# A change to a kernel

A Trainium2 kernel in raw Bass. Each change is traced through the code before it is run; then its result is given, and at the end why.

## The inputs

From the reference program:

~~~python
kernel_name = 'mk_gnn_preln_d2_gnn_r8_99d4df'
~~~

The reference program's inputs, by name, type and shape:

~~~text
x: float32 [6250, 256]
src: int32 [206250]
dst: int32 [206250]
edge_type_8: int32 [206250]
L0_gnn_weight: float32 [8, 256, 256]
L0_gnn_bias: float32 [256]
L1_gnn_W: float32 [256, 256]
L1_gnn_b: float32 [256]
~~~

## The kernel

This version passes the check below. Parts that the changes do not touch are left out, as marked.

~~~python
import concourse.bass as bass
from concourse import mybir
from contextlib import ExitStack
P = 128
LOT = 3
WIN = 16
HALF = 64
LOTS = 11
SUB = 8
SPAN = 4
PAIR = 2
PAD_DST = 30000.0
PAD_NEXT = 31000.0
FAR = 64.0
# ... lines 15 to 21 left out
HOTS = 5
AHEAD = 4
NBANK = 3
NHOT = 6
WRAP = 3
# ... lines 27 to 33 stand in the diff
NOUT = 4
PROJECT_AT = (3, 7)
class Dims:
    def __init__(self, n, e, d, rel):
        self.n, self.e, self.d, self.rel = n, e, d, rel
        self.nb = d // P
        self.cps = LOT * LOTS
# ... lines 41 to 44 left out
        self.ncol = self.kt * P * LOT
        self.cols = self.segs * self.cps + LOT
        self.tg = GATHERED
        self.td = self.tiles - self.tg
# ... lines 49 to 54 stand in the diff
        self.last_rows = n - (P * (self.tiles - 1) - HALF)
def ahead(value):
    return not isinstance(value, int) or value > 0
def program(nc, x, src, dst, etype, w0, b0, w1, b1, out):
    f32, bf16, i32, i16 = mybir.dt.float32, mybir.dt.bfloat16, mybir.dt.int32, mybir.dt.int16
    ALU, ACT, AX = mybir.AluOpType, mybir.ActivationFunctionType, mybir.AxisListType
    D = Dims(x.shape[0], src.shape[0], x.shape[1], w0.shape[0])
    N, E, DF, R, NB, KT, T = D.n, D.e, D.d, D.rel, D.nb, D.kt, D.tiles
    DF3 = 3 * DF
    LIM = 2 * P - WIN
    table0 = nc.dram_tensor("table0", (T * P, DF), f32).ap()
# ... lines 66 to 72 stand in the diff
        def sb(name, shape, dt, ctx=whole):
            return ctx.enter_context(nc.sbuf_tensor(name, shape, dt))
        def sem(name, ctx=whole):
            return ctx.enter_context(nc.semaphore(name))
        ident = sb("ident", [P, P], f32)
        identb = sb("identb", [P, P], bf16)
        ones = sb("ones", [P, P], bf16)
        iota = sb("iota", [P, R * WIN], bf16)
        iota4 = sb("iota4", [P, P, SPAN], bf16)
        LE = LOT * P
        eps = sb("eps", [P, 1], f32)
# ... lines 84 to 91 stand in the diff
        n_inside = sb("n_inside", [1, 1], i32)
        offr = sb("offr", [1, D.segs, 12], i32)
        dinv = sb("dinv", [P, T], f32)
        ps_slot = whole.enter_context(nc.psum_tensor("ps_slot", [P, 6, 512], f32))
        ps_proj = whole.enter_context(nc.psum_tensor("ps_proj", [P, 512], f32))
        ps_aux = whole.enter_context(nc.psum_tensor("ps_aux", [P, 512], f32))
        with ExitStack() as pro:
# ... lines 99 to 113 left out
            ef = [ef012[:, i, :, :] for i in range(3)] + [sb("ef3", [P, KT, LE], f32, pro)[:, :, :]]
            inw, top = ef[3], ef[0].bitcast(i32)
            KC = KT * LOT
            ends = sb("ends", [P, 2, KC], f32, pro)
# ... lines 118 to 126 stand in the diff
            onec = sb("onec", [P, 1], f32, pro)
            chunk_id = sb("chunk_id", [P, KT], i32, pro)
            seg_i = sb("seg_i", [P, KT], i32, pro)
# ... lines 130 to 136 stand in the diff
            nb = sb("nb", [P, T], f32, pro)
            full = E // (P * LE)
# ... lines 139 to 188 left out
            def _(eng):
# ... lines 190 to 202 left out
                eng.wait_ge(S["const"], 8)
                def store_records():
# ... lines 205 to 211 stand in the diff
                    eng.activation(rs[:, a:b], mv[:, a:b, 1], ACT.Sqrt, bias=eps[:, :]).then_inc(S["sd"], 1)
                def first(li):
                    eng.wait_ge(S["nbias"], li + 1)
                    a, b = XL[li]
                    for t in range(a, b):
                        last = eng.activation(xres[:, t, :], xres[:, t, :], ACT.Relu, scale=rs[:, t:t + 1], bias=nb[:, t:t + 1])
                    last.then_inc(S["h32"], 1)
                def copy_weights(r):
                    eng.wait_ge(S["wtp"], r + 1)
                    eng.activation(w0t[:, r, :, :].rearrange("p b o -> p (b o)"), ps_slot[:, (n_edge + r) % 6, 0:NB * DF], ACT.Copy).then_inc(S["wcp"], 1)
# ... lines 222 to 253 left out
            def _(eng):
# ... lines 255 to 260 left out
                eng.iota(chunk_id[:, :], [[P, KT]], base=0, channel_multiplier=1).then_inc(S["const"], 1)
                eng.memset(ident[:, :], 0.0).then_inc(S["cnst0"], 1)
                eng.memset(identb[:, :], 0.0).then_inc(S["cnst0"], 1)
                eng.wait_ge(S["cnst0"], 2)
                for m in (ident, identb):
                    eng.affine_select(out=m[:, :], in_=m[:, :], compare_op=ALU.not_equal, fill=1.0, base=0,
                                      pattern=[[-1, P]], channel_multiplier=1).then_inc(S["const"], 1)
                eng.iota(iota[:, :], [[1, R * WIN]], base=0, channel_multiplier=0,
                         allow_small_or_imprecise_dtypes=True).then_inc(S["const"], 1)
                eng.iota(iota4[:, :, :], [[1, P], [0, SPAN]], base=-HALF, channel_multiplier=0,
                         allow_small_or_imprecise_dtypes=True).then_inc(S["const"], 1)
                eng.memset(ones[:, :], 1.0).then_inc(S["const"], 1)
                eng.memset(onec[:, :], 1.0)
# ... lines 274 to 283 stand in the diff
                eng.memset(unsorted[:, :, LE - 1:LE], 0.0)
                eng.wait_ge(S["ends"], 1)
                eng.tensor_tensor(unsorted[:, :, 0:LE - 1], ef[3][:, :, 0:LE - 1], ef[3][:, :, 1:LE], ALU.subtract).then_inc(S["unsorted"], 1)
            @block.vector
            def _(eng):
                seg_f, base, rel, orig = (small[:, i, :] for i in range(4))
# ... lines 290 to 320 left out
                def stats(li):
# ... lines 322 to 324 left out
                    for t in range(a, b):
                        last = eng.bn_stats(st6[:, t, :], xres[:, t, :])
# ... lines 327 to 398 left out
                    check_part(n)
                eng.wait_ge(S["cntp"], 1)
# ... lines 401 to 408 stand in the diff
                eng.wait_ge(S["const"], 8)
                eng.wait_ge(S["edge"], 1)
                n = 0
                for a in (0, 1):
                    for k in range(KT):
                        if ahead(n - 5):
                            eng.wait_ge(S["acp"], n - 5)
                        for q in range(LOT):
                            last = eng.transpose(ps_slot[:, n % 6, q * P:(q + 1) * P], ef[a][:, k, q * P:(q + 1) * P], ident[:, :])
                        last.then_inc(S["etp"], 1)
# ... lines 419 to 424 left out
                for r in range(R):
# ... lines 426 to 431 left out
                    for ib in range(NB):
                        for ob in range(NB):
                            last = eng.transpose(ps_slot[:, (n + r) % 6, ib * DF + ob * P:ib * DF + (ob + 1) * P],
                                                 wld[:, r, ob, ib * P:(ib + 1) * P], ident[:, :])
                    last.then_inc(S["wtp"], 1)
                eng.wait_ge(S["below"], KC)
# ... lines 438 to 445 stand in the diff
                eng.wait_ge(S["inw"], 1)
                eng.matmul(ps_aux[0:1, 0:1], cnt_in[:, :], onec[:, :], start=True, stop=True).then_inc(S["cntp"], 1)
        def shared(layer):
            return dict(table=(table0, table1)[layer], table1=table1, out=out, idxT=idxT, ident=ident,
# ... lines 450 to 452 left out
        with nc.If(inside == E):
            both_layers(nc, D, dict(table0=table0, table1=table1, x=x, x1_d=x1_d, out=out, idxT=idxT, key=keyT,
                                    records=records, firstx=firstx, startp=startp, offr=offr, iota=iota, iota4=iota4, ident=ident,
                                    identb=identb, ones=ones, w0t=w0t, w1s=w1s, bias0=bias0, bias1=bias1,
                                    dinv=dinv, ps_slot=ps_slot, ps_proj=ps_proj, ps_aux=ps_aux))
# ... lines 458 to 460 left out
def finishing(nc, D, layer, V, ctx, path):
# ... lines 462 to 464 left out
    R = D.rel if first else 1
    NB, DF, DF3, T = D.nb, D.d, 3 * D.d, D.tiles
    xres, ps_proj, dinv = V.get("xres"), V["ps_proj"], V["dinv"]
    def sb(name, shape, dt):
        return ctx.enter_context(nc.sbuf_tensor(f"{name}_{path}{layer}", shape, dt))
    def sem(name):
        return ctx.enter_context(nc.semaphore(f"{path}{layer}_{name}"))
# ... lines 472 to 474 left out
    v2 = sb("v2", [P, 2], f32)
    r2 = sb("r2", [P, 2], f32)
    ab = sb("ab", [P, 2], f32)
    x1 = sb("x1", [P, DF], f32)
    h32 = sb("h32", [P, DF], f32)
    r1 = sb("r1", [P, DF], f32) if first else None
# ... lines 481 to 487 left out
    s_x1 = sem("x1")
    E = {k: sem("e_" + k) for k in ("stat", "agg", "cnt", "v2", "sd", "r2", "a", "ab", "h32", "hi", "r1",
                                    "mid", "lo", "st", "y", "z", "o", "self_mm", "deg", "xin")}
    def tile_io(eng, t, n=None):
# ... lines 492 to 527 left out
    def finish_dve(eng, t, n=None):
# ... lines 529 to 541 left out
            eng.tensor_scalar(v2[:, 0:1], mv[:, 1:2], 1e-5, None, ALU.add).then_inc(E["v2"], 1)
# ... lines 543 to 548 left out
            eng.scalar_tensor_tensor(ab[:, 1:2], mv[:, 0:1], -1.0, ab[:, 0:1], ALU.mult, ALU.mult).then_inc(E["ab"], 1)
            eng.wait_ge(E["h32"], t + 1)
            eng.wait_ge(E["hi"], t + 1)
            eng.tensor_tensor(r1[:, :], h32[:, :], hs[:, 0:DF], ALU.subtract).then_inc(E["r1"], 1)
            eng.wait_ge(E["r1"], t + 1)
            eng.wait_ge(E["mid"], t + 1)
            eng.tensor_tensor(hs[:, 2 * DF:DF3], r1[:, :], hs[:, DF:2 * DF], ALU.subtract).then_inc(E["lo"], 1)
# ... lines 556 to 572 left out
    def project(eng, t, part, act_share=True):
# ... lines 574 to 579 left out
        if first:
            if part == 0:
                eng.matmul(ps_proj[:, 0:DF], V["onef"][:, :], V["bias0"][:, :], start=True, stop=False)
            for r in range(part * R // 2, (part + 1) * R // 2):
                for b in range(NB):
                    last = eng.matmul(ps_proj[:, 0:DF], tile_in[:, b, r, :], V["w0t"][:, r, b, :], start=False,
                                      stop=(r == R - 1 and b == NB - 1))
        else:
            last = eng.matmul(ps_proj[:, 0:DF], tile_in[:, part, 0, :], V["w1s"][:, part, :],
                              start=(part == 0), stop=(part == 1))
        if part == 1:
            last.then_inc(s_proj, 1)
    return dict(tile_in=tile_in, hs=hs, E=E, s_proj=s_proj, s_x1=s_x1, s_cpv=s_cpv, s_cpa=s_cpa, s_mark=s_mark,
                tile_io=tile_io, finish_act=finish_act, finish_dve=finish_dve, scale=scale, leaky=leaky, residual=residual, project=project)
class Plan:
    def __init__(self, D):
        self.nlot = D.segs * LOTS
        self.tlot = D.tg * LOTS
        self.lots = self.nlot + self.tlot
        self.tail = self.nlot + SEAM
        last_window = D.nsub * 5 // 11
        self.counts_end = FIRST_WIN + last_window + LEAD + 4
        self.win = {}
# ... lines 603 to 614 stand in the diff
            self.turn_at[due - 14 if b else 10] = b
        self.turn_win = {}
        for n, b in self.turn_at.items():
            self.turn_win[b] = min(w for m, ws in self.win.items() if m + LEAD > n for w in ws)
# ... lines 619 to 624 left out
        self.self_tiles = {-1 - i: ab for i, ab in enumerate(own)}
        selfs = {(g, a // BATCH) for g, (a, _) in self.self_tiles.items()}
        started = set()
        pe, n, half = 0.0, 0, 0
# ... lines 629 to 635 stand in the diff
                pe += 0.6
            limit = (n + 1) * PACE + (3.0 if n < self.nlot else 0.0)
            while (half or todo or selfs) and pe + 1.6 <= limit and len(self.pieces.get(n, ())) < (2 if n < self.tail + self.tlot else 4):
# ... lines 639 to 669 left out
        self.before = [max([j for j in range(i) if self.bank[j] == self.bank[i]], default=None) for i in range(len(order))]
# ... lines 671 to 680 left out
    def choose(self, D, n, todo, selfs, counted, stored):
# ... lines 682 to 686 left out
        now = self.stash[-1][0] if self.stash else 0
        return min(ready, key=lambda u: (n >= self.tail and not 0 <= u[0] < EARLY_GROUPS, u[1] != now, u[1], u[0]))
# ... lines 689 to 692 left out
def both_layers(nc, D, V):
# ... lines 694 to 700 stand in the diff
    NW = D.nw
    HW = P // HALVES
    HSUB = HW // SUB
    GC = GROUP * P
    PL = Plan(D)
# ... lines 706 to 711 stand in the diff
    NCLOSE = len(close_bank)
    with ExitStack() as ctx:
        def sb(name, shape, dt):
            return ctx.enter_context(nc.sbuf_tensor(f"{name}_f", shape, dt))
        def sem(name):
            return ctx.enter_context(nc.semaphore(f"f_{name}"))
        acc = sb("acc", [P, NQ, (WRAP + 1) * P], f32)
        rows = sb("rows", [P, RING0 * LOT * DF], f32)
        rows0 = rows[:, :].rearrange("p (k c d) -> p k c d", c=LOT, d=DF)
        rows1 = rows[:, :].bitcast(bf16)[:, 0:RING1 * LOT * DF3].rearrange("p (k c d) -> p k c d", c=LOT, d=DF3)
        onehot = sb("onehot", [P, HOTS, LOT, W], f32)
# ... lines 723 to 731 stand in the diff
        r1 = sb("r1", [P, DF], f32)
# ... lines 733 to 735 left out
        v2 = sb("v2", [P, 2], f32)
# ... lines 737 to 749 stand in the diff
        hots = sb("hots", [P, NHOT * SPAN * (MW + P)], bf16)
        hot_m = hots[:, 0:NHOT * SPAN * MW].rearrange("p (a s m) -> p a s m", s=SPAN, m=MW)
        hot_lo = hots[:, NHOT * SPAN * MW:].rearrange("p (a l s) -> p a l s", l=P, s=SPAN)
        staging = sb("staging", [P, 2, T, HW], bf16)
        abuf = sb("abuf", [P, 2, GROUP * HALVES, BATCH * HW], bf16)
        stash = sb("stash", [P, 2, BATCH, DF3], bf16)
        sums_e = sb("sums_e", [P, NB, EARLY_GROUPS * GC], f32)
# ... lines 757 to 762 stand in the diff
        xin, zz, yy, hh = (spare[:, a * DF:b * DF].rearrange("p (a d) -> p a d", d=DF)
# ... lines 764 to 766 left out
        s_iota = sem("iota")
# ... lines 768 to 770 left out
        s_rows1 = [sem(f"rows_second{k}") for k in range(RING1)]
# ... lines 772 to 778 stand in the diff
        s_proj = sem("projected")
        s_look = sem("looked")
        s_less = sem("less")
        s_off = sem("offsets")
        s_rec = sem("records")
        s_hi = sem("key_parts")
        s_kw = sem("keys")
# ... lines 786 to 794 left out
        s_dn = sem("dense")
# ... lines 796 to 802 stand in the diff
        s_y = sem("y")
# ... lines 804 to 809 left out
        def ring_before(s):
            if s == 0:
                return 0
# ... lines 813 to 818 stand in the diff
        def tiles_stored(t):
# ... lines 820 to 846 left out
        def chain_slots(t):
            base = (t + 1) * LOTS + 9 if t < T - 2 else PL.nlot + 1 + 2 * (t - (T - 2))
# ... lines 849 to 856 left out
        def _(eng):
# ... lines 858 to 866 stand in the diff
                for i in range(SPAN):
                    eng.indirect_dma_start(recs[:, i * 2 * P:(i + 1) * 2 * P], None, V["records"],
                                           bass.IndirectOffsetOnAxis(ap=record[:, i:i + 1], axis=0)).then_inc(s_rec, 16)
            for n in range(PL.nlot):
# ... lines 871 to 875 left out
                if n >= RING0:
                    eng.wait_ge(s_pe, n - RING0 + 1)
                for c in range(LOT):
                    eng.indirect_dma_start(rows0[:, k, c, :], None, V["table0"],
                                           bass.IndirectOffsetOnAxis(ap=idxT[:, n * LOT + c:n * LOT + c + 1], axis=0)).then_inc(s_rows[k], 16)
# ... lines 881 to 889 left out
        def _(eng):
# ... lines 891 to 922 left out
            def load_x1(k):
                t = PL.order[k]
                if k >= NOUT:
# ... lines 926 to 935 stand in the diff
                if t == 0:
                    eng.dma_start(V["out"][0:HALF, :], zz[HALF:P, k % NOUT, :]).then_inc(s_o[k % NOUT], 16)
                elif t == T - 1:
                    eng.dma_start(V["out"][D.n - D.last_rows:D.n, :], zz[0:D.last_rows, k % NOUT, :]).then_inc(s_o[k % NOUT], 16)
                else:
                    eng.dma_start(V["out"][t * P - HALF:(t + 1) * P - HALF, :], zz[:, k % NOUT, :]).then_inc(s_o[k % NOUT], 16)
# ... lines 942 to 944 left out
            for n in range(PL.slots + 4):
                if n < PL.nlot and n % LOTS == 0:
# ... lines 947 to 952 stand in the diff
                while loaded_u < len(PL.units) and PL.first_slot[loaded_u] <= n + 3 and BATCH * (PL.units[loaded_u][1] + 1) <= stored:
# ... lines 954 to 969 left out
        def _(eng):
            def wrap(s):
                eng.wait_ge(s_acc, s * LOTS)
                eng.activation(acc[:, :, 0:P], acc[:, :, WRAP * P:(WRAP + 1) * P], ACT.Copy).then_inc(s_ring, 1)
            def clear(a, done):
# ... lines 975 to 981 stand in the diff
                if w % HSUB == 0 and h >= 2:
                    eng.wait_ge(s_cw[h % 2], 16 * (h // 2))
                eng.wait_ge(s_cnt, w + 1)
                eng.activation(staging[:, h % 2, :, (w % HSUB) * SUB:(w % HSUB + 1) * SUB],
                               count_bank(w)[:, 0:SPAN * MW].rearrange("p (d t) -> p t d", t=T), ACT.Copy).then_inc(s_ev, 1)
            def copy_keys(b):
# ... lines 988 to 990 left out
                for i, to in enumerate((key_e, lo_e)):
                    eng.activation(to[:, b % 2, :, :].rearrange("p w s -> p s w"),
                                   turned(b)[:, i * SPAN * P:(i + 1) * SPAN * P].rearrange("p (s w) -> p s w", s=SPAN), ACT.Copy).then_inc(s_ke, 1)
# ... lines 994 to 1011 left out
            def build_gap(n):
                if n >= 2:
                    eng.wait_ge(s_oh, n - 1)
                for c in range(LOT):
                    last = eng.activation(gap[:, n % 2, c, :], iota[:, :], ACT.Abs, scale=-1.0, bias=V["key"][:, n * LOT + c:n * LOT + c + 1])
# ... lines 1017 to 1052 left out
                if n in STAGE_C:
                    stage_c(STAGE_C[n])
# ... lines 1055 to 1076 stand in the diff
            def starts(s):
                return values(V["offr"][0:1, s, 0:LOTS], LIM, "the window starts are clamped to 0..LIM when they are computed")
            def accumulate(n, off, adds):
                s, j = divmod(n if n < PL.nlot else n - PL.nlot, LOTS)
                eng.wait_ge(s_pe, n + 1)
                if n > 0:
                    eng.wait_ge(s_acc, n)
# ... lines 1084 to 1091 left out
                else:
                    home, cols, a = sums_g, NB, s * P
                    eng.wait_ge(s_da, adds)
# ... lines 1095 to 1108 stand in the diff
                if t >= 2:
                    eng.wait_ge(s_st[t % 2], 32 * (t // 2))
# ... lines 1111 to 1117 stand in the diff
                eng.wait_ge(E["agg"], t + 1)
                eng.tensor_scalar(v2[:, 0:1], mv[:, 1:2], 1e-5, None, ALU.add).then_inc(E["v2"], 1)
            def stage_b(t):
                eng.wait_ge(E["sd"], t + 1)
                eng.reciprocal(r2[:, :], r2[:, :]).then_inc(E["r2"], 1)
                eng.wait_ge(E["r2"], t + 1)
                eng.tensor_scalar(dinv[:, t:t + 1], r2[:, 1:2], 1.0, None, ALU.mult)
                eng.tensor_tensor(ab[:, 0:1], r2[:, 0:1], r2[:, 1:2], ALU.mult).then_inc(E["a"], 1)
                eng.wait_ge(E["a"], t + 1)
                eng.scalar_tensor_tensor(ab[:, 1:2], mv[:, 0:1], -1.0, ab[:, 0:1], ALU.mult, ALU.mult).then_inc(E["ab"], 1)
            def stage_c(t):
                eng.wait_ge(E["h32"], t + 1)
                eng.wait_ge(E["hi"], t + 1)
                if t > 0:
                    eng.wait_ge(E["lo"], t)
                eng.tensor_tensor(r1[:, :], h32[:, :], hs[:, t % 2, 0:DF], ALU.subtract).then_inc(E["r1"], 1)
            def stage_d(t):
                eng.wait_ge(E["r1"], t + 1)
# ... lines 1136 to 1160 stand in the diff
                    if b > 0:
# ... lines 1162 to 1168 stand in the diff
                    eng.scalar_tensor_tensor(lo_w[:, :, :], hi_i[:, :, :], -float(P), rec2[:, :, :, 1], ALU.mult, ALU.add).then_inc(s_kw, 1)
                    eng.tensor_tensor(key_w[:, :, :], key_w[:, :, :], hi_i[:, :, :], ALU.add).then_inc(s_kw, 1)
            def build_hot(w):
# ... lines 1172 to 1177 left out
                eng.tensor_tensor(hot_lo[:, w % NHOT, :, :], iota4[:, :, :],
                                  lo_e[:, b % 2, k, :].unsqueeze(1).to_broadcast([P, P, SPAN]), ALU.is_equal).then_inc(s_hot, 1)
# ... lines 1180 to 1184 left out
            def add_dense(u, half, lots_added):
# ... lines 1186 to 1200 left out
                to = home[:, half, a:a + n]
# ... lines 1202 to 1219 left out
            eng.memset(xt[:, :, :], 0.0).then_inc(E["x0"], 1)
            eng.tensor_copy(bias_w[:, 0, :], V["bias0"][:, :]).then_inc(s_bp, 1)
            eng.wait_ge(s_bp, 1)
            eng.tensor_tensor(bias_r[0], V["bias0"][:, :], bias_w[:, 0, :], ALU.subtract).then_inc(s_bp, 1)
            eng.wait_ge(s_bp, 2)
            eng.tensor_copy(bias_w[:, 1, :], bias_r[0]).then_inc(s_bp, 1)
            eng.wait_ge(s_bp, 3)
            eng.tensor_tensor(bias_r[1], bias_r[0], bias_w[:, 1, :], ALU.subtract).then_inc(s_bp, 1)
# ... lines 1228 to 1239 stand in the diff
                    s, j = divmod(lot if lot < PL.nlot else lot - PL.nlot, LOTS)
                    if j == 0:
# ... lines 1242 to 1251 stand in the diff
                if n in STAGE_A:
                    stage_a(STAGE_A[n])
# ... lines 1254 to 1256 left out
                    stage_c(STAGE_C[n])
                if n in STAGE_D:
# ... lines 1259 to 1265 stand in the diff
                    if w % HSUB == HSUB - 1:
                        add_own(w // HSUB)
                if n in PL.count_at:
# ... lines 1269 to 1273 left out
                for k in PL.fin.get(n - 1, ()):
                    close(k)
# ... lines 1276 to 1282 stand in the diff
                eng.wait_ge(s_oh, n + 1)
                if n >= NBANK:
# ... lines 1285 to 1307 stand in the diff
                if part == 0:
                    eng.wait_ge(s_acc, min(t + 1, SEGS) * LOTS)
                    if t > 0:
                        eng.wait_ge(E["x1"], t)
                    eng.wait_ge(s_b3, 16)
                    eng.matmul(ps_proj[:, 0:DF], V["ones"][0:3, :], bias3[:, :], start=True, stop=False)
                for r in range(part * R // 2, (part + 1) * R // 2):
                    for b in range(NB):
                        last = eng.matmul(ps_proj[:, 0:DF], acc[:, b * R + r, a:a + P], V["w0t"][:, r, b, :], start=False,
                                          stop=(r == R - 1 and b == NB - 1))
                if part == 1:
                    last.then_inc(s_proj, 1)
            def count(w):
# ... lines 1321 to 1326 left out
                for j in range(SPAN):
                    last = eng.matmul(o[:, j * MW:(j + 1) * MW], hot_lo[:, w % NHOT, :, j], hot_m[:, w % NHOT, j, :], start=True, stop=True)
                last.then_inc(s_cnt, 1)
            def turn_keys(b):
# ... lines 1331 to 1333 left out
                for k, of in enumerate((key_w, lo_w)):
                    for i in range(SPAN):
                        last = eng.transpose(turned(b)[:, (k * SPAN + i) * P:(k * SPAN + i + 1) * P], of[:, i, :], identb[:, :])
# ... lines 1337 to 1398 left out
def aggregate_any(nc, D, layer, V):
    f32, bf16, i32 = mybir.dt.float32, mybir.dt.bfloat16, mybir.dt.int32
    ALU, AX = mybir.AluOpType, mybir.AxisListType
    first = layer == 0
    R = D.rel if first else 1
    NB, DF, DF3, T, E_, CH = D.nb, D.d, 3 * D.d, D.tiles, D.e, D.chunks
    SW = DF + 4
    NROW = T * P * R
    idxT, ps_slot, ps_aux, dinv, ident = (V[k] for k in ("idxT", "ps_slot", "ps_aux", "dinv", "ident"))
# ... lines 1408 to 1411 left out
    with ExitStack() as ctx:
        def sb(name, shape, dt):
            return ctx.enter_context(nc.sbuf_tensor(f"{name}_a{layer}", shape, dt))
        def sem(name):
            return ctx.enter_context(nc.semaphore(f"a{layer}_{name}"))
# ... lines 1417 to 1419 left out
        tile_in, hs, E = F["tile_in"], F["hs"], F["E"]
# ... lines 1421 to 1434 left out
        s_ld, s_idx, s_kidx, s_row, s_old = sem("ld"), sem("idx"), sem("kidx"), sem("row"), sem("old")
# ... lines 1436 to 1438 left out
        SETUP, STEPS = 4, 11 if first else 10
# ... lines 1440 to 1598 left out
                        eng.tensor_reduce(dinv[:, bass.ds(t, 1)], big[:, :, DF], AX.X, ALU.add).then_inc(E["deg"], 1)
# ... lines 1600 to 1602 left out
                        eng.tensor_tensor(selff[:, :], hs[:, 0:DF], hs[:, DF:2 * DF], ALU.add).then_inc(E["cnt"], 1)
                        eng.wait_ge(E["cnt"], t + 1)
                        eng.tensor_tensor(selff[:, :], selff[:, :], hs[:, 2 * DF:DF3], ALU.add).then_inc(E["stat"], 1)
# ... lines 1606 to 1635 left out
~~~

## The check

Each version is built for the chip and then run in the instruction-level simulator with its race detector on. The run must end, and the outputs must be finite and agree with the reference within bounds. A version can fail by a data race, a semaphore race, a deadlock, NaN or inf, wrong values, a read of memory that it has not written, or a refusal by the build. The simulator fills memory that was never written with NaN and refuses most reads of bytes that still belong to an earlier tile. The race detector takes semaphore waits and drains, with what follows from them, as order. Queue order serves between TensorE's matmuls and transposes, except in the row-tile case below; on another engine it does not order a compute instruction's write after an earlier compute instruction's read, whatever the distance. It also counts as data races, when nothing orders them, two engines on one PSUM bank and 32-partition quadrant, reads included; two matmuls from different row tiles of one tiling mode into one bank and quadrant; and two Pool instructions in which different Q7 cores both read or both write the same 16 partitions, the cores being counted from each operand's start partition. A wait on an engine's compute instruction covers its earlier compute instructions. Most reads of SBUF or PSUM bytes last written under another tensor's name are refused, padding included.

## Change 1, to the kernel above

~~~diff
--- before.py
+++ after.py
@@ -27,7 +27,7 @@
 COUNT_BANK = 3
 NCOUNT = 3
 LEAD = 3
-STEPS = 2
+PARTS = ((0, 8), (1, 7), (2, 6), (3, 4, 5))
 SEAM = 8
 PACE = 3.85
 FIRST_WIN = 13
@@ -49,6 +49,9 @@
         self.nw = P // SUB
         self.nsub = self.td * self.nw
         self.sets = -(-self.nsub // P)
+        self.nall = self.nsub + self.tg * self.nw
+        self.looks = self.sets + 1
+        assert self.sets * P == self.nsub and self.tg * self.nw <= P
         self.groups = self.td // GROUP
         self.batches = self.tiles // BATCH
         assert self.groups * GROUP == self.td and self.batches * BATCH == self.tiles
@@ -66,7 +69,7 @@
     table1 = nc.dram_tensor("table1", (T * P, DF3), bf16).ap()
     x1_d = nc.dram_tensor("x1_d", (T * P, DF), f32).ap()
     ends_d = nc.dram_tensor("ends_d", (2, D.ncol + SPAN), f32).ap()
-    records = nc.dram_tensor("records", (D.ncol * P + SPAN * P, 2), i16).ap()
+    records = nc.dram_tensor("records", (D.ncol * P + (SPAN + 1) * P, 2), i16).ap()
     offs_d = nc.dram_tensor("offs_d", (KT, P), i32).ap()
     whole = ExitStack()
     with whole:
@@ -84,8 +87,8 @@
         bias0 = sb("bias0", [1, DF], f32)
         bias1 = sb("bias1", [P, DF], f32)
         w0t = sb("w0t", [P, R, NB, DF], f32)
-        firstx = sb("firstx", [P, D.sets], i32)
-        startp = sb("startp", [P, D.sets, SPAN], f32)
+        firstx = sb("firstx", [P, D.looks], i32)
+        startp = sb("startp", [P, D.looks, SUB + 1], f32)
         w1s = sb("w1s", [P, NB, DF], f32)
         idxT = sb("idxT", [P, D.cols], i32)
         keyT = sb("keyT", [P, D.cols], f32)
@@ -118,9 +121,9 @@
             near = sb("near", [P, 2, KC], f32, pro)
             bad = sb("bad", [P, KC], f32, pro)
             padf = sb("padf", [2, SPAN], f32, pro)
-            padr = sb("padr", [SPAN, 2 * P], i16, pro)
+            padr = sb("padr", [SPAN + 1, 2 * P], i16, pro)
             nbad = sb("nbad", [P, 5], f32, pro)
-            wst_i = sb("wst_i", [P, D.nsub], i32, pro)
+            wst_i = sb("wst_i", [P, D.nall], i32, pro)
             nends = sb("nends", [P, KC], f32, pro)
             half_w = sb("half_w", [P, 1], bf16, pro)
             cnt_in = sb("cnt_in", [P, 1], f32, pro)
@@ -130,7 +133,7 @@
             small = sb("small", [P, 6, KT], f32, pro)
             relT = sb("relT", [KT, P], i32, pro)
             wld = sb("wld", [P, R, NB, DF], f32, pro)
-            below = sb("below", [P, KC, D.nsub], bf16, pro)
+            below = sb("below", [P, KC, D.nall], bf16, pro)
             st6 = sb("st6", [P, T, 6], f32, pro)
             mv = sb("mv", [P, T, 2], f32, pro)
             rs = sb("rs", [P, T], f32, pro)
@@ -205,7 +208,7 @@
                     eng.wait_ge(S["rec"], 2)
                     eng.dma_start(records[0:D.ncol * P, :].rearrange("(k p j) q -> p k (j q)", p=P, j=LE),
                                   rec[:, :, :, :].rearrange("p k j q -> p k (j q)")).then_inc(S["recw"], 16)
-                    eng.dma_start(records[D.ncol * P:(D.ncol + SPAN) * P, :].rearrange("(c e) q -> c (e q)", c=SPAN), padr[:, :]).then_inc(S["recw"], 16)
+                    eng.dma_start(records[D.ncol * P:(D.ncol + SPAN + 1) * P, :].rearrange("(c e) q -> c (e q)", c=SPAN + 1), padr[:, :]).then_inc(S["recw"], 16)
                 def root(li):
                     a, b = XL[li]
                     eng.wait_ge(S["agg"], li + 1)
@@ -274,10 +277,13 @@
                 eng.memset(half_w[:, :], 0.5)
                 eng.memset(padr[:, :], int(PAD_DST))
                 eng.memset(eps[:, :], 1e-5).then_inc(S["const"], 1)
-                eng.iota(startp[:, :, :], [[SUB * P, D.sets], [PAIR, SPAN]], base=D.tg * P - HALF, channel_multiplier=SUB,
+                eng.iota(startp[:, D.sets, :], [[1, SUB + 1]], base=-HALF, channel_multiplier=SUB,
+                         allow_small_or_imprecise_dtypes=True)
+                eng.iota(startp[:, 0:D.sets, :], [[SUB * P, D.sets], [1, SUB + 1]], base=D.tg * P - HALF, channel_multiplier=SUB,
                          allow_small_or_imprecise_dtypes=True).then_inc(S["const"], 1)
                 eng.memset(padf[:, :], PAD_DST).then_inc(S["padf"], 1)
-                eng.iota(wst_i[:, :], [[SUB, D.nsub]], base=D.tg * P - HALF, channel_multiplier=0).then_inc(S["wst"], 1)
+                eng.iota(wst_i[:, D.nsub:D.nall], [[SUB, D.tg * D.nw]], base=-HALF, channel_multiplier=0)
+                eng.iota(wst_i[:, 0:D.nsub], [[SUB, D.nsub]], base=D.tg * P - HALF, channel_multiplier=0).then_inc(S["wst"], 1)
                 eng.wait_ge(S["ld_e"], 16 * 3 * n_edma)
                 for i in range(2):
                     eng.tensor_copy(rec[:, :, :, i], er[i][:, :, :]).then_inc(S["rec"], 1)
@@ -401,8 +407,8 @@
                 eng.tensor_scalar(n_inside[:, :], ps_aux[0:1, 0:1], 0.0, None, ALU.max).then_inc(S["cnt"], 1)
                 eng.wait_ge(S["subp"], 1)
                 eng.wait_ge(S["tail"], 1)
-                for b in range(D.sets):
-                    m = min(P, D.nsub - b * P)
+                for b in range(D.looks):
+                    m = min(P, D.nall - b * P)
                     eng.tensor_scalar(firstx[0:m, b:b + 1], ps_proj[0:m, b:b + 1], KC * P / 2.0, float(P), ALU.add, ALU.mult).then_inc(S["subc"], 1)
             @block.tensor
             def _(eng):
@@ -438,8 +444,8 @@
                 eng.wait_ge(S["acp"], 2 * KT)
                 eng.wait_ge(S["ecp"], 1)
                 eng.wait_ge(S["wcp"], R)
-                for b in range(D.sets):
-                    m = min(P, D.nsub - b * P)
+                for b in range(D.looks):
+                    m = min(P, D.nall - b * P)
                     for i in range(KC):
                         last = eng.matmul(ps_proj[0:m, b:b + 1], below[:, i, b * P:b * P + m], half_w[:, :], start=(i == 0), stop=(i == KC - 1))
                 last.then_inc(S["subp"], 1)
@@ -603,12 +609,18 @@
         for w in range(D.nsub):
             self.win.setdefault(FIRST_WIN + w * last_window // D.nsub, []).append(w)
         counted = [FIRST_WIN + ((g + 1) * GROUP * D.nw - 1) * last_window // D.nsub + LEAD + 9 for g in range(D.groups)]
-        self.look, self.fetch, self.count_at, self.key_at, self.turn_at = {}, {}, {}, {}, {}
+        self.look, self.fetch, self.count_at, self.key_at, self.turn_at = {1: D.sets}, {}, {}, {}, {}
+        self.degree_out, self.degree_in = {9: D.sets}, {11: D.sets}
+        for i in range(len(PARTS)):
+            self.count_at[len(PARTS) + i] = (D.sets, i)
+        self.looked = [0, D.sets] + list(range(1, D.sets))
         for b in range(D.sets):
             due = FIRST_WIN + b * P * last_window // D.nsub
             self.look[due - 50 if b else 0] = b
-            for i in range(STEPS):
+            for i in range(len(PARTS)):
                 self.count_at[(due - 48 if b else 0) + i] = (b, i)
+            self.degree_out[due - 44 if b else 4] = b
+            self.degree_in[due - 42 if b else 6] = b
             self.fetch[due - 32 if b else 5] = b
             for i in range(2):
                 self.key_at[(due - 18 if b else 8) + i] = (b, i)
@@ -629,7 +641,7 @@
         while todo or selfs or half or n < self.tail + self.tlot:
             pe = max(pe, n * PACE)
             if n < self.nlot:
-                pe += 1.4 + 0.28 * len(self.win.get(n - LEAD, ())) + (3.45 if n >= LOTS and n % LOTS in PROJECT_AT else 0.0)
+                pe += 1.23 + 0.28 * len(self.win.get(n - LEAD, ())) + (3.45 if n >= LOTS and n % LOTS in PROJECT_AT else 0.0)
             elif n == self.nlot:
                 pe += 14.0
             elif self.tail <= n < self.tail + self.tlot:
@@ -694,7 +706,7 @@
     f32, bf16, i16, i32 = mybir.dt.float32, mybir.dt.bfloat16, mybir.dt.int16, mybir.dt.int32
     ALU, ACT, AX = mybir.AluOpType, mybir.ActivationFunctionType, mybir.AxisListType
     R, NB, DF, DF3, T, SEGS, TG = D.rel, D.nb, D.d, 3 * D.d, D.tiles, D.segs, D.tg
-    NQ = NB * R + 1
+    NQ = NB * R
     W = R * WIN
     LIM = 2 * P - WIN
     MW = T * PAIR
@@ -706,6 +718,7 @@
     idxT, iota, iota4, ident, identb, dinv, ps_slot, ps_proj, ps_aux = (
         V[k] for k in ("idxT", "iota", "iota4", "ident", "identb", "dinv", "ps_slot", "ps_proj", "ps_aux"))
     table1, x1_d = V["table1"], V["x1_d"]
+    degrees_d = nc.dram_tensor("degrees_d", (D.looks * P, SUB), f32).ap()
     counts_d = nc.dram_tensor("counts_d", (D.td * HALVES, P, T * HW), bf16).ap()
     dense_bank = (ps_aux[:, :], ps_slot[:, COUNT_BANK + 2, :], ps_slot[:, COUNT_BANK + 1, :], ps_slot[:, COUNT_BANK, :])
     close_bank = (ps_slot[:, 0, 0:DF], ps_slot[:, 1, 0:DF], ps_slot[:, 2, 0:DF], ps_proj[:, 0:DF])
@@ -723,9 +736,7 @@
         gap = sb("gap", [P, 2, LOT, W], bf16)
         onedst = sb("onedst", [P, 2, D.cps, WIN], bf16)
         off_b = sb("off_b", [P, D.cps], bf16)
-        lotdst = sb("lotdst", [P, 2, LOTS, WIN], bf16)
-        scr = sb("scr", [P, P], f32)
-        type_i = scr[:, 0:D.cps].bitcast(i32)
+        type_i = sb("type_i", [P, D.cps], i32)
         xt = sb("xt", [P, 2, DF], f32)
         x1 = sb("x1", [P, 2, DF], f32)
         h32 = sb("h32", [P, DF], f32)
@@ -737,13 +748,16 @@
         r2 = sb("r2", [P, 2], f32)
         ab = sb("ab", [P, 2], f32)
         iota_m = sb("iota_m", [P, MW], bf16)
-        recs = sb("recs", [P, SPAN * P * 2], i16)
-        rec2 = recs[:, :].rearrange("p (s e q) -> p s e q", s=SPAN, q=2)
+        LOOK = (SPAN + 1) * P
+        recs = sb("recs", [P, LOOK * 2], i16)
+        rec2 = recs[:, 0:SPAN * P * 2].rearrange("p (s e q) -> p s e q", s=SPAN, q=2)
         record = sb("record", [P, SPAN], i32)
-        n_less = sb("n_less", [P, SPAN], f32)
+        n_less = sb("n_less", [P, SUB + 1], f32)
+        degrees = sb("degrees", [P, 2, SUB], f32)
         hi_i = sb("hi_i", [P, SPAN, P], i16)
-        key_w = sb("key_w", [P, SPAN, P], bf16)
-        lo_w = sb("lo_w", [P, SPAN, P], bf16)
+        kl_w = sb("kl_w", [P, 2 * SPAN, P], bf16)
+        key_w, lo_w = kl_w[:, 0:SPAN, :], kl_w[:, SPAN:2 * SPAN, :]
+        less = kl_w[:, :, :].rearrange("p s e -> p (s e)")
         key_e = sb("key_e", [P, 2, P, SPAN], bf16)
         lo_e = sb("lo_e", [P, 2, P, SPAN], bf16)
         bias3 = sb("bias3", [3, DF], bf16)
@@ -757,6 +771,7 @@
         GCOLS = (TG + 1) * P
         acc_flat = acc[:, :, :].rearrange("p q w -> p (q w)")
         sums_g = acc_flat[:, 0:NB * GCOLS].rearrange("p (b c) -> p b c", b=NB)
+        recs_g = staging[:, 1, :, :].rearrange("p t w -> p (t w)").bitcast(i16)[:, 0:2 * LOOK]
         sums_l = staging[:, :, :, :].rearrange("p a t w -> p (a t w)").bitcast(f32)[:, 0:NB * 3 * GC].rearrange("p (b c) -> p b c", b=NB)
         sums_h = hots[:, 0:2 * NB * GC].bitcast(f32).rearrange("p (b c) -> p b c", b=NB)
         spare = acc_flat[:, NB * GCOLS:]
@@ -772,7 +787,9 @@
         s_gap = sem("gap")
         s_oh = sem("onehot")
         s_od = sem("onedst")
-        s_ld = sem("lotdst")
+        s_deg = sem("degrees")
+        s_do = [sem(f"degrees_out{b}") for b in range(D.looks)]
+        s_di = [sem(f"degrees_in{b}") for b in range(D.looks)]
         s_pe = sem("lot_summed")
         s_acc = sem("lot_added")
         s_ring = sem("acc_ring")
@@ -796,7 +813,7 @@
         s_da = sem("dense_added")
         s_xt = [sem(f"xt{i}") for i in range(2)]
         s_st = [sem(f"stored{i}") for i in range(2)]
-        E = {k: sem("e_" + k) for k in ("x0", "cnt", "deg", "x1", "stat", "agg", "v2", "sd", "r2", "a", "ab", "h32", "hi", "r1", "mid", "lo")}
+        E = {k: sem("e_" + k) for k in ("x0", "x1", "stat", "agg", "v2", "sd", "r2", "a", "ab", "h32", "hi", "r1", "mid", "lo")}
         s_zero = sem("zero")
         s_gz = sem("gathered_zero")
         s_pj = sem("projected1")
@@ -813,6 +830,8 @@
             return ring_ops(s) + (1 if s % WRAP == 0 else 0)
         def block_of(t):
             return (t % WRAP) * P
+        def look_of(t):
+            return D.sets if t < TG else (t - TG) * D.nw // P
         def counts_stored(g):
             n = (g + 1) * GROUP * HALVES
             return ((n + 1) // 2, n // 2)
@@ -858,9 +877,9 @@
             eng.iota(iota_m[:, :], [[int(FAR), PAIR], [1, T]], base=0, channel_multiplier=0,
                      allow_small_or_imprecise_dtypes=True).then_inc(s_iota, 1)
             def look(b):
-                if b > 0:
+                if 0 < b < D.sets:
                     eng.wait_ge(s_kw, 2 * b)
-                eng.indirect_dma_start(recs[:, :], None, V["records"],
+                eng.indirect_dma_start(recs[:, :] if b < D.sets else recs_g, None, V["records"],
                                        bass.IndirectOffsetOnAxis(ap=V["firstx"][:, b:b + 1], axis=0)).then_inc(s_look, 16)
             def fetch(b):
                 eng.wait_ge(s_off, b + 1)
@@ -926,10 +945,21 @@
                     eng.wait_ge(s_z, k - NOUT + 1)
                 else:
                     eng.wait_ge(s_proj, T)
-                    eng.wait_ge(E["deg"], T)
                 for i in range(2):
                     eng.wait_ge(s_st[i], 32 * tiles_stored(T - 1)[i])
                 eng.dma_start(xin[:, k % NOUT, :], x1_d[t * P:(t + 1) * P, :]).then_inc(s_xi[k % NOUT], 16)
+            def windows_of(b):
+                return (D.nall - b * P, 0) if b == D.sets else (P, TG + b * (P // D.nw))
+            def degrees_out(b):
+                m = windows_of(b)[0]
+                eng.wait_ge(s_deg, PL.looked.index(b) + 1)
+                eng.dma_start(degrees_d[b * P:b * P + m, :], degrees[0:m, PL.looked.index(b) % 2, :]).then_inc(s_do[b], 16)
+            def degrees_in(b):
+                m, t = windows_of(b)
+                eng.wait_ge(s_do[b], 16)
+                with nc.allow_non_contiguous_dma(reason="a thousand degrees change from windows to partitions"):
+                    eng.dma_start(dinv[:, t:t + m // D.nw],
+                                  degrees_d[b * P:b * P + m, :].rearrange("(t w) s -> (w s) t", w=D.nw)).then_inc(s_di[b], 16)
             def put_out(k):
                 t = PL.order[k]
                 eng.wait_ge(s_z, k + 1)
@@ -947,6 +977,10 @@
                     load_x(n // LOTS)
                 if n == PL.nlot:
                     load_x(T - 1)
+                if n in PL.degree_out:
+                    degrees_out(PL.degree_out[n])
+                if n in PL.degree_in:
+                    degrees_in(PL.degree_in[n])
                 if n - 1 in STAGE_D:
                     store(STAGE_D[n - 1])
                     stored = STAGE_D[n - 1] + 1
@@ -975,7 +1009,6 @@
                 eng.activation(acc[:, :, a:a + P], ident[:, :].unsqueeze(1).to_broadcast([P, NQ, P]), ACT.Copy, scale=0.0).then_inc(done, 1)
             def clear_tile(t):
                 eng.wait_ge(s_proj, t + 1)
-                eng.wait_ge(E["deg"], t + 1)
                 clear(block_of(t), s_ring)
             def evacuate(w):
                 h = w // HSUB
@@ -1055,22 +1088,16 @@
         @block.vector
         def _(eng):
             def build_onedst(q):
-                if q >= 2:
+                m = q - SEGS
+                if m >= 2:
                     eng.wait_ge(s_pe, (q - 1) * LOTS)
-                a = (q if q < SEGS else q - SEGS) * D.cps
-                keys = V["key"][:, a:a + D.cps]
+                keys = V["key"][:, m * D.cps:(m + 1) * D.cps]
                 eng.tensor_scalar(type_i[:, :], keys, -(WIN - 1) / 2.0, 1.0 / WIN, ALU.add, ALU.mult).then_inc(s_od, 1)
-                eng.wait_ge(s_od, 3 * q + 1)
+                eng.wait_ge(s_od, 3 * m + 1)
                 eng.scalar_tensor_tensor(off_b[:, :], type_i[:, :], -float(WIN), keys, ALU.mult, ALU.add).then_inc(s_od, 1)
-                eng.wait_ge(s_od, 3 * q + 2)
-                eng.tensor_tensor(onedst[:, q % 2, :, :], iota[:, 0:WIN].unsqueeze(1).to_broadcast([P, D.cps, WIN]),
+                eng.wait_ge(s_od, 3 * m + 2)
+                eng.tensor_tensor(onedst[:, m % 2, :, :], iota[:, 0:WIN].unsqueeze(1).to_broadcast([P, D.cps, WIN]),
                                   off_b[:, :].unsqueeze(2).to_broadcast([P, D.cps, WIN]), ALU.is_equal).then_inc(s_od, 1)
-                if q < SEGS:
-                    eng.wait_ge(s_od, 3 * q + 3)
-                    parts = onedst[:, q % 2, :, :].rearrange("p (j c) w -> p j c w", c=LOT)
-                    eng.tensor_tensor(lotdst[:, q % 2, :, :], parts[:, :, 0, :], parts[:, :, 1, :], ALU.add).then_inc(s_ld, 1)
-                    eng.wait_ge(s_ld, 2 * q + 1)
-                    eng.tensor_tensor(lotdst[:, q % 2, :, :], lotdst[:, q % 2, :, :], parts[:, :, 2, :], ALU.add).then_inc(s_ld, 1)
             def values(a, most, why):
                 return nc.values_load_multi_w_load_instructions(
                     a, engines=(mybir.EngineType.DVE,), min_val=0, max_val=most, skip_runtime_bounds_check_because=why)[1]
@@ -1095,14 +1122,6 @@
                 win = home[:, :, a:a + 2 * P][:, :, bass.ds(off[j], WIN)]
                 part = ps_slot[:, n % NBANK if n < PL.nlot else (n - PL.nlot) % 2, 0:cols * WIN].rearrange("p (q w) -> p q w", w=WIN)
                 eng.tensor_tensor(win, part, win, ALU.add).then_inc(s_acc, 1)
-            def degree(t):
-                eng.wait_ge(s_acc, min(t + 1, SEGS) * LOTS)
-                if t > 0:
-                    eng.wait_ge(E["deg"], t)
-                a = block_of(t)
-                eng.tensor_tensor(scr[:, :], acc[:, NQ - 1, a:a + P], ident[:, :], ALU.mult).then_inc(E["cnt"], 1)
-                eng.wait_ge(E["cnt"], t + 1)
-                eng.tensor_reduce(dinv[:, t:t + 1], scr[:, :], AX.X, ALU.add).then_inc(E["deg"], 1)
             def stage_a(t):
                 eng.wait_ge(s_proj, t + 1)
                 eng.wait_ge(s_xt[t % 2], 16 * (t // 2 + 1))
@@ -1111,7 +1130,7 @@
                 eng.tensor_tensor(x1[:, t % 2, :], ps_proj[:, 0:DF], xt[:, t % 2, :], ALU.add).then_inc(E["x1"], 1)
                 eng.wait_ge(E["x1"], t + 1)
                 eng.bn_stats(st6[:, :], x1[:, t % 2, :]).then_inc(E["stat"], 1)
-                eng.wait_ge(E["deg"], t + 1)
+                eng.wait_ge(s_di[look_of(t)], 16)
                 eng.wait_ge(E["stat"], t + 1)
                 eng.tensor_scalar(v2[:, 1:2], dinv[:, t:t + 1], 1.0, None, ALU.add)
                 eng.bn_aggr(mv[:, :], st6[:, :]).then_inc(E["agg"], 1)
@@ -1136,25 +1155,30 @@
                 eng.wait_ge(E["mid"], t + 1)
                 eng.tensor_tensor(hs[:, t % 2, 2 * DF:DF3], r1[:, :], hs[:, t % 2, DF:2 * DF], ALU.subtract).then_inc(E["lo"], 1)
             def offsets(b, step):
+                k = PL.looked.index(b)
                 if step == 0:
-                    eng.wait_ge(s_look, 16 * (b + 1))
-                    if b > 0:
+                    eng.wait_ge(s_look, 16 * (k + 1))
+                    if 0 < b < D.sets:
                         eng.wait_ge(s_tp, b)
                         eng.wait_ge(s_rec, 16 * SPAN * b)
-                found = recs[:, :].rearrange("p (e q) -> p e q", q=2)[:, :, 0]
-                less = key_w[:, :, :].rearrange("p s e -> p (s e)")
-                done = 2 * SPAN * b + 4 * step
-                for i in (step, SPAN - 1 - step):
+                found = (recs[:, :] if b < D.sets else recs_g).rearrange("p (e q) -> p e q", q=2)[:, :, 0]
+                done = 2 * (k * (SUB + 1) + sum(len(part) for part in PARTS[:step]))
+                for v in PARTS[step]:
                     if done > 0:
                         eng.wait_ge(s_less, done)
-                    m = (i + 1) * P
-                    eng.tensor_scalar(less[:, 0:m], found[:, 0:m], V["startp"][:, b, i:i + 1], None, ALU.is_lt).then_inc(s_less, 1)
+                    m = ((v + 1) // PAIR + 1) * P
+                    eng.tensor_scalar(less[:, 0:m], found[:, 0:m], V["startp"][:, b, v:v + 1], None, ALU.is_lt).then_inc(s_less, 1)
                     eng.wait_ge(s_less, done + 1)
-                    eng.tensor_reduce(n_less[:, i:i + 1], less[:, 0:m], AX.X, ALU.add).then_inc(s_less, 1)
+                    eng.tensor_reduce(n_less[:, v:v + 1], less[:, 0:m], AX.X, ALU.add).then_inc(s_less, 1)
                     done += 2
-                if step == STEPS - 1:
+                if step == len(PARTS) - 1:
                     eng.wait_ge(s_less, done)
-                    eng.tensor_scalar(record[:, :], n_less[:, :], V["firstx"][:, b:b + 1], None, ALU.add).then_inc(s_off, 1)
+                    if b < D.sets:
+                        eng.tensor_scalar(record[:, :], n_less[:, 0:SUB].rearrange("p (i q) -> p i q", q=PAIR)[:, :, 0],
+                                          V["firstx"][:, b:b + 1], None, ALU.add).then_inc(s_off, 1)
+                    if k >= 2:
+                        eng.wait_ge(s_do[PL.looked[k - 2]], 16)
+                    eng.tensor_tensor(degrees[:, k % 2, :], n_less[:, 1:SUB + 1], n_less[:, 0:SUB], ALU.subtract).then_inc(s_deg, 1)
             def window_keys(b, step):
                 if step == 0:
                     eng.wait_ge(s_rec, 16 * SPAN * (b + 1))
@@ -1162,7 +1186,7 @@
                         eng.wait_ge(s_tp, b)
                     eng.tensor_scalar(hi_i[:, :, :], rec2[:, :, :, 1], HALF - (P - 1) / 2.0, 1.0 / P, ALU.add, ALU.mult).then_inc(s_hi, 1)
                     for i in range(SPAN):
-                        last = eng.tensor_scalar(key_w[:, i, :], rec2[:, i, :, 0], V["startp"][:, b, i:i + 1], FAR, ALU.subtract, ALU.mult)
+                        last = eng.tensor_scalar(key_w[:, i, :], rec2[:, i, :, 0], V["startp"][:, b, PAIR * i:PAIR * i + 1], FAR, ALU.subtract, ALU.mult)
                     last.then_inc(s_hi, 1)
                 else:
                     eng.wait_ge(s_hi, 2 * b + 2)
@@ -1228,12 +1252,11 @@
             eng.wait_ge(s_bp, 4)
             eng.tensor_copy(bias_w[:, 2, :], bias_r[1]).then_inc(s_bp, 1)
             eng.wait_ge(s_iota, 1)
-            build_onedst(0)
             off = None
             adds = lots_added = 0
             for n in range(PL.slots):
                 now = PL.lot_at(n)
-                if now is not None and now % LOTS == LOTS // 2 and now // LOTS + 1 < SEGS + TG:
+                if now is not None and now % LOTS == LOTS // 2 and SEGS <= now // LOTS + 1 < SEGS + TG:
                     build_onedst(now // LOTS + 1)
                 lot = PL.lot_at(n - 1)
                 if lot is not None:
@@ -1242,10 +1265,6 @@
                         off = starts(s)
                     accumulate(lot, off, adds)
                     lots_added = lot + 1
-                    if lot < PL.nlot and j == LOTS - 1:
-                        degree(s)
-                        if s == SEGS - 1:
-                            degree(T - 1)
                 for u, half in PL.pieces.get(n - 1, ()):
                     add_dense(u, half, lots_added)
                     adds = piece_no(u, half) + 1
@@ -1259,7 +1278,6 @@
                     stage_d(STAGE_D[n])
                 if n == PL.tail - 1:
                     eng.wait_ge(s_proj, T)
-                    eng.wait_ge(E["deg"], T)
                     eng.memset(sums_g[:, :, :], 0.0).then_inc(s_gz, 1)
                     eng.wait_ge(s_gz, 1)
                 for w in PL.win.get(n - LEAD - 1, ()):
@@ -1276,7 +1294,6 @@
         @block.tensor
         def _(eng):
             def sum_lot(n):
-                q, j = divmod(n, LOTS)
                 o = ps_slot[:, n % NBANK, :]
                 k = n % RING0
                 eng.wait_ge(s_rows[k], 16 * LOT * (n // RING0 + 1))
@@ -1285,23 +1302,22 @@
                     eng.wait_ge(s_acc, n - NBANK + 1)
                 for b in range(NB):
                     for c in range(LOT):
-                        eng.matmul(o[:, b * W:(b + 1) * W], rows0[:, k, c, b * P:(b + 1) * P], onehot[:, n % HOTS, c, :],
-                                   start=(c == 0), stop=(c == LOT - 1))
-                eng.wait_ge(s_ld, 2 * (q + 1))
-                eng.matmul(o[:, NB * W:NB * W + WIN], V["ones"][:, :], lotdst[:, q % 2, j, :], start=True, stop=True).then_inc(s_pe, 1)
+                        last = eng.matmul(o[:, b * W:(b + 1) * W], rows0[:, k, c, b * P:(b + 1) * P], onehot[:, n % HOTS, c, :],
+                                          start=(c == 0), stop=(c == LOT - 1))
+                last.then_inc(s_pe, 1)
             def sum_second(n):
                 q, j = divmod(n, LOTS)
                 m = n - PL.nlot
                 o = ps_slot[:, m % 2, :]
                 k = m % RING1
                 eng.wait_ge(s_rows1[k], 16 * LOT * (m // RING1 + 1))
-                eng.wait_ge(s_od, 3 * (q + 1))
+                eng.wait_ge(s_od, 3 * (q - SEGS + 1))
                 eng.wait_ge(s_acc, max(PL.nlot, n - 1))
                 for b in range(NB):
                     for c in range(LOT):
                         for p in range(3):
                             last = eng.matmul(o[:, b * WIN:(b + 1) * WIN], rows1[:, k, c, p * DF + b * P:p * DF + (b + 1) * P],
-                                              onedst[:, q % 2, j * LOT + c, :], start=(c == 0 and p == 0), stop=(c == LOT - 1 and p == 2))
+                                              onedst[:, (q - SEGS) % 2, j * LOT + c, :], start=(c == 0 and p == 0), stop=(c == LOT - 1 and p == 2))
                 last.then_inc(s_pe, 1)
             def project(t, part):
                 a = block_of(t)
~~~

### Trace

**Step 1. The hunks in order.**
- Constants: `STEPS` becomes `PARTS`, four tuples holding 9 thresholds.
- Dims: `nall`, `looks = sets + 1`, one assert of two conditions.
- `records` gains one row group of P.
- `firstx` and `startp` get a column for the extra look, and `startp` gets SUB+1 thresholds.
- `padr`, `wst_i` and `below` grow, and so does the write of `padr`.
- Two extra iotas.
- The `firstx` evacuation and its matmuls run over `looks`.
- Plan: `look = {1: D.sets}`, `degree_out`, `degree_in`, `looked`, and a cost constant.
- `NQ` loses the degree plane. `degrees_d` is new DRAM.
- `lotdst` and `scr` go, and `type_i` becomes a tensor.
- `recs` grows; `degrees`, `kl_w` and the view `recs_g` over `staging[:, 1]` arrive.
- Semaphores: `s_ld` out; `s_deg`, `s_do[b]`, `s_di[b]` in; `E["cnt"]` and `E["deg"]` out.
- `look(b)` changes its wait and destination. SP gains `degrees_out` and `degrees_in`.
- `clear_tile` loses a wait. `build_onedst` is only for the second layer. `degree(t)` is removed.
- `stage_a` waits on `s_di`. `offsets`, `window_keys`, `sum_lot` and `sum_second` are reworked.

**Step 2. Thresholds and pads.** The parts are (0,8), (1,7), (2,6), (3,4,5), so each v from 0 to 8 occurs once. `m = ((v+1)//2 + 1)*P` gives P for v=0 and 5P for v=8, which equals `LOOK` = 640. `kl_w` has 2*4*128 = 1024 columns, so `less[:, 0:640]` fits. `done` starts at 2*(9k + 0, 2, 4, 6) and ends at 2*(9k + 9), which matches two increments per threshold. `record` takes v = 0, 2, 4, 6, the old PAIR starts. `window_keys` uses the same columns through `PAIR * i`. The counts close.

**Step 3. `less` against `lo_w`.** `less` now reaches into the first P columns of `lo_w`. Can it overwrite data that PE still transposes? For 0 < b < sets, `eng.wait_ge(s_tp, b)` precedes the write. For the extra look, the parts run at slots 4 to 7, before `window_keys(0, 0)` at slot 8. Closed.

**Step 4. `onedst`.** With m = q - SEGS, the waits are 3m+1 and 3m+2, and PE waits `3 * (q - SEGS + 1)`. The first build comes when `now // LOTS + 1` equals SEGS. The third and later ones wait for `(q - 1) * LOTS` lots, which covers the block that used the same parity. This balances.

**Step 5. Removed degree work.** `degree` read `acc[:, NQ - 1, ...]`, and the `E["deg"]` wait in `clear_tile` protected that plane. With the plane gone, `clear_tile` needs only `s_proj`. The final matmul of `sum_lot` carried `s_pe`; now `last.then_inc(s_pe, 1)` does. `dinv` is read in `stage_a` after `s_di[look_of(t)]` reaches 16, and each b has its own semaphore. `stage_b` rewrites `dinv[:, t]` later on DVE, after that wait.

**Step 6. `degrees` slots.** k=0 and k=1 use slots 0 and 1. k=2 waits for `s_do[PL.looked[0]]`, so the DMA has read slot 0. SP waits for `s_deg` at k+1, and DVE increments in that order. Sound.

**Step 7. `recs_g` in `staging`.** It lies in the same named tensor. The reads are in DVE slots 4 to 7. ACT writes staging half 1 only after `s_cnt`, which follows `s_hot` from DVE work on windows in later slots. The DVE reads therefore precede the evacuation through the chain.

**Step 8. `firstx` for the extra look.** The evacuation writes only `0:m`, m = `tg * nw`, while the look uses `firstx[:, b:b + 1]` on all partitions. Are the other rows filled? The `S["tail"]` wait directly before that evacuation may belong to a fill, but its producer is left out. No finding rests on this.

**Step 9. The looks and `s_look`.** Plan gives `look[0] = 0` and `look[1] = D.sets`. The old guard was `if b > 0: eng.wait_ge(s_kw, 2 * b)`, so a second look was issued only after the keys of the first had been made. DVE had passed its `s_look` wait by then, and at most one look was in flight. Now the guard is `if 0 < b < D.sets`, which exempts b = D.sets.

Run on Pool: slot 0 issues look(0) into `recs` with s_look += 16, then three row gathers. Slot 1 issues look(D.sets) into `recs_g` with s_look += 16. The printed slot loop waits on `s_pe` only for `n >= RING0`, and no wait for look(0) to complete is printed. `fetch(0)`, which waits on `s_off`, is scheduled at slot 5, too late to separate slots 0 and 1.

DVE in `offsets(0, 0)` has k=0 and executes `eng.wait_ge(s_look, 16)`. Can increments of the second look meet it? Under "DMA: Bandwidth & Descriptors" the Trainium skill says DMAs through the same engine or queue do not complete in an ordered way. It also says that when two DMAs in flight share one semaphore, early engine completions of the later one can fill the earlier one's count. For example, 10 engine increments from look(0) and 6 from look(D.sets) reach 16 while `recs` is partly unwritten.

**Step 10. Does another line order them?** The later DVE wait for k=1 is `s_look >= 32` at slot 4, which covers both looks, but `recs` has already been read at slots 0 to 3. The row gathers between the looks use `s_rows[k]`, and Pool does not wait on those before slot 1. Separate semaphores exist for `s_do` and `s_di`, none for the looks. The third look waits on `s_kw >= 2`, which follows DVE's wait for 32, so only the first pair overlaps. The suspicion stands.

**Step 11. Weighing.** The overlap of two increments of 16 on `s_look`, with a wait at 16 between them, exists on every schedule and comes in the opening slots. It also leaves the read of `recs` unordered, but the ambiguous wait is the root and comes first. The unseen fill of `firstx` is a lesser doubt. The forecast is a semaphore race on `s_look`.

Verdict before the run: it fails with a semaphore race (chance of passing: 14 in 100).

### Result

The version failed with a semaphore race.

~~~text
SemaphoreRace: DVE (I-13986) waits for semaphore $187 f_looked >= 16, which can be met by Pool (I-759) (incremented it to 16) and also by Pool (I-771) (incremented it to 32): on hardware the wait may pass after either.
~~~

## Trying a fix

Step 9 found it: DVE I-13986 waits for `f_looked >= 16`, while Pool I-759, `look(0)`, and I-771, `look(D.sets)`, raise it to 16 and 32 unordered. The extra look needs its own semaphore, which keeps both looks in flight without holding Pool back.

~~~diff
--- before.py
+++ after.py
@@ -795,5 +795,5 @@
         s_ring = sem("acc_ring")
         s_proj = sem("projected")
-        s_look = sem("looked")
+        s_look = [sem("looked"), sem("looked_gathered")]
         s_less = sem("less")
         s_off = sem("offsets")
@@ -881,5 +881,5 @@
                     eng.wait_ge(s_kw, 2 * b)
                 eng.indirect_dma_start(recs[:, :] if b < D.sets else recs_g, None, V["records"],
-                                       bass.IndirectOffsetOnAxis(ap=V["firstx"][:, b:b + 1], axis=0)).then_inc(s_look, 16)
+                                       bass.IndirectOffsetOnAxis(ap=V["firstx"][:, b:b + 1], axis=0)).then_inc(s_look[b // D.sets], 16)
             def fetch(b):
                 eng.wait_ge(s_off, b + 1)
@@ -1158,5 +1158,5 @@
                 k = PL.looked.index(b)
                 if step == 0:
-                    eng.wait_ge(s_look, 16 * (k + 1))
+                    eng.wait_ge(s_look[b // D.sets], 16 * (b % D.sets + 1))
                     if 0 < b < D.sets:
                         eng.wait_ge(s_tp, b)
~~~

The ordinary looks count 16, 32 and so on alone; each later one follows `s_kw`, hence the DVE wait for its predecessor. The extra look meets only its own wait for 16. One more semaphore is used. The `n_less` and `kl_w` reuse is covered by `s_less`. The remaining doubt is a hidden second fault, chiefly the rows of `firstx` beyond `tg * nw`, whose likely fill is left out. Chance of passing: 80 in 100.

The patched version passed the check.

The run confirms that each look's wait is now met by its own increments alone; the patched version was not run on a chip. The patch cures the fault and gives up no overlap and no part of the change. The forecast credits the reuse of `kl_w` to `s_less` alone. For the later looks it also rests on `eng.wait_ge(s_tp, b)`, because PE transposes `key_w` and `lo_w`.

## Why change 1 failed

The deciding rule comes from the message and the Trainium skill's page "DMA: Bandwidth & Descriptors": with two DMAs in flight on one semaphore, the later one's engine completions can fill the earlier one's count. Before the change, `if b > 0: eng.wait_ge(s_kw, 2 * b)` held each later look until DVE had made the previous keys. A chip could read part of `recs` before it has landed. That harm is not run.

The trace in hindsight. The forecast was right. Steps 9 and 10 decided it, and they hold: step 9 finds the exempted guard and the shared count, and its split of 10 and 6 engine increments is a fair instance of the page's warning. Step 10 correctly places DVE's wait for 32 at slot 4 and limits the overlap to the first pair. Step 7 is loose: it orders the `recs_g` reads before the evacuation by a chain through `s_hot`, and the opening lines of `count(w)`, where PE would wait on it, are left out. Step 8 rested on left-out lines, the producer of `S["tail"]`. The patched version keeps those lines unchanged, and the check accepts them.

To carry over. When a change lets a second DMA be issued before the first one's wait has passed, check whether both increment one semaphore and a wait counts the first alone. Then give each its own semaphore, or order the second's increments after that wait or after the first's completion. One wait for the sum of both is sound, as with the three gathers of a lot on `s_rows[k]`.
